# A change to a kernel

A Trainium2 kernel in raw Bass. Each change is traced through the code before it is run; then its result is given, and at the end why.

## The inputs

From the reference program:

~~~python
kernel_name = 'mk_metaformer_d1_conv_nhwc1024_r4_0f139f'
~~~

The reference program's inputs, by name, type and shape:

~~~text
x: float32 [8, 16, 16, 256]
L0_conv_Wq: float32 [256, 256]
L0_conv_bq: float32 [256]
L0_conv_Wk: float32 [256, 256]
L0_conv_bk: float32 [256]
L0_conv_Wv: float32 [256, 256]
L0_conv_bv: float32 [256]
L0_conv_Wo: float32 [256, 256]
L0_conv_bo: float32 [256]
L0_conv_sigma: float32 [1]
L0_ffn_wg: float32 [256, 8]
L0_ffn_w1: float32 [8, 256, 1024]
L0_ffn_w2: float32 [8, 1024, 256]
~~~

## The kernel

This version passes the check below. Parts that the changes do not touch are left out, as marked.

~~~python
import numpy as np
from contextlib import ExitStack
import concourse.bass as bass
from concourse import mybir
B, HH, WW, D = 8, 16, 16, 256
TB = HH * WW
N = B * TB
P = 128
DC = D // P
NT = N // P
E, F = 8, 1024
CAP = N // E
FC = F // P
EPS_C, EPS_T = 1e-6, 1e-5
EXTRA = E + 2
COL_LOGIT, COL_MEAN, COL_TOK = D, D + E, D + E + 1
VW = D + EXTRA
RW = E * VW
MW = VW + E
# ... lines 20 to 22 left out
EARLY = B - 2
# ... lines 24 to 53 left out
        self.eng, self.sem, self.n = eng, sem, 0
# ... lines 55 to 61 left out
def build(nc, x, Wq, bq, Wk, bk, Wv, bv, Wo, bo, sigma, wg, w1, w2, tables_in, eye, tokens, slots, out):
# ... lines 63 to 65 left out
    with ctx:
        def sb(name, shape, dt=f32):
            return ctx.enter_context(nc.sbuf_tensor(name, shape, dt))
        def bank(name):
            return ctx.enter_context(nc.psum_tensor(name, [P, 512], f32))
        def sem(name):
            return ctx.enter_context(nc.semaphore(name))
# ... lines 73 to 78 left out
        ident = ident_sb[:, :]
        token = sb("token", [P, NT])
        ones = sb("ones", [P, P], bf16)
        w1_in_sb, w2_in_sb = sb("w1_in_sb", [P, DC, F]), sb("w2_in_sb", [P, FC, D])
        wq_sb, wk_sb, wv_sb, wo_sb = (w2_in_sb[:, DC * n:DC * (n + 1), :] for n in range(4))
        bq_sb, bv_sb, bo_cols = sb("bq_sb", [P, DC]), sb("bv_sb", [P, DC]), sb("bo_cols", [P, DC])
        bv_wide, bo_wide = sb("bv_wide", [P, DC, P]), sb("bo_wide", [P, DC, P])
        ones_wide = sb("ones_wide", [P, P])
        bo_sb = sb("bo_sb", [P, D])
        wg_sb = sb("wg_sb", [P, DC, E])
        sigma_sb = sb("sigma_sb", [P, 1])
        decay = sb("decay", [P, 2])
        mask_row, mask_col = sb("mask_row", [P, P]), sb("mask_col", [P, 2 * TB])
        a_high, a_low = (sb(f"a_{n}", [P, DC, D], f32r) for n in ("high", "low"))
        woT = sb("woT", [P, DC, VW])
        m_high, m_low = (sb(f"m_{n}", [P, DC, MW], f32r) for n in ("high", "low"))
        wgc = sb("wgc", [P, DC, EXTRA])
        ow = sb("ow", [P, EXTRA])
        qbias = sb("qbias", [P, DC])
        obias = sb("obias", [P, D])
        scrap = sb("scrap", [P, 1])
        minus_half = sb("minus_half", [P, NT])
        sl_sb = sb("sl", [P, NT * VW])
        sl = sl_sb[:, :].rearrange("p (t r) -> p t r", t=NT)
        x_sb = sl_sb[:, 0:NT * D].rearrange("p (t d) -> p t d", t=NT)
        stats = sb("stats", [P, NT, 6])
# ... lines 105 to 114 stand in the diff
        esum, einv = ([sb(f"{n}{j}", [P, 4]) for j in range(2)] for n in ("esum", "einv"))
        ratio = sb("ratio", [P, 2])
        pT = sb("pT", [P, 2, TB])
        row = [sb(f"row{j}", [P, 2, VW]) for j in range(2)]
        row_last, slot_last = sb("row_last", [P, 2, VW]), sb("slot_last", [P, 2], i32)
        lmax, rmax = sb("lmax", [P, 2]), sb("rmax", [P, 2])
        ranked = sb("ranked", [P, 2, E])
        chosen = sb("chosen", [P, 2, E], bf16)
        both = sb("both", [P, E], bf16)
        before = [sb(f"before{j}", [P, E], bf16) for j in range(2)]
        counted, loc = sb("counted", [P, 2, E]), sb("loc", [P, 2])
        place_of = [sb(f"place_of{j}", [P, 2]) for j in range(2)]
        slot = [sb(f"slot{j}", [P, 2], i32) for j in range(2)]
        empty = sb("empty", [P, VW])
        ss_g, var_g, rstd_g, gsum, ginv, gate_g = (sb(n, [P, NT]) for n in ("ss_g", "var_g", "rstd_g", "gsum", "ginv", "gate_g"))
        lmax_g, shift_g = [sb(f"lmax_g{j}", [P, 2]) for j in range(2)], [sb(f"shift_g{j}", [P, 2, E]) for j in range(2)]
        exp_g = [sb(f"exp_g{j}", [P, 2, E]) for j in range(2)]
        xs = [sb(f"xs{j}", [P, 2, D]) for j in range(2)]
        xg_high, xg_low = ([sb(f"xg_{n}{j}", [P, DC, CAP], f32r) for j in range(2)] for n in ("high", "low"))
        w1_high, w1_low = ([sb(f"w1_{n}{j}", [P, DC, F], f32r) for j in range(2)] for n in ("high", "low"))
        w2_high, w2_low = ([sb(f"w2_{n}{j}", [P, FC, D], f32r) for j in range(2)] for n in ("high", "low"))
        h_high, h_low = ([sb(f"h_{n}{j}", [P, FC, CAP], f32r) for j in range(2)] for n in ("high", "low"))
        y = [sb(f"y{j}", [P, 2, D]) for j in range(2)]
        goal = [sb(f"goal{j}", [P, 2], i32) for j in range(2)]
        xn2, onehot, sl_early = [xn, s_col], [y[0], e_col], sl[:, 0:2, :]
        place_row = bv_wide[:, :, :].rearrange("p a b -> p (a b)")
        square_g = [[pT[:, 0, :], pT[:, 1, :]], [b[:, :, :].rearrange("p a b -> p (a b)") for b in (e_row, s_row)]]
        def two_banks(name):
            return ctx.enter_context(nc.psum_tensor(name, [P, 2, 512], f32))
        def halves(a):
            return a.rearrange("p (a b) -> p a b", a=2)
        bank_xT, bank_q, bank_s, bank_pT = (bank(f"bank_{n}") for n in ("xT", "q", "s", "pT"))
        ps_xT, ps_q, ps_s, ps_pT = (halves(b[:, :]) for b in (bank_xT, bank_q, bank_s, bank_pT))
        ps_v, ps_o = two_banks("banks_v"), two_banks("banks_o")
        ps_count = halves(ps_v[:, 0, MW:MW + 2 * E])
        ps_count_late = halves(bank_xT[:, 0:2 * E])
        ps_x0 = [ps_q[:, 0, :], ps_s[:, 0, :]]
        ps_s_last = [ps_s[:, 0, :], ps_xT[:, 1, :]]
        ps_pT_last = [ps_pT, ps_q]
        ps_wgsum, ps_qbias, ps_obias, ps_ow = bank_pT[:, 0:E], bank_pT[:, E:E + DC], ps_o[:, 1, 0:D], ps_o[:, 1, D:VW]
        ps_wo_wgc = ps_o[:, 0, 0:DC * EXTRA].rearrange("p (a b) -> p a b", a=DC)
        ps_h = [ps_xT, ps_q, ps_s, halves(ps_v[:, 0, :])]
        ps_y = [halves(ps_v[:, 1, :]), ps_pT]
        ps_gT = [halves(ps_o[:, j, :]) for j in range(2)]
        ps_y_last = [ps_gT[0][:, 0, :], ps_y[1][:, 1, :]]
        const_in, eye_in, weights_in, wv_in, small_in, wg_in, token_in = (sem(n) for n in (
            "const_in", "eye_in", "weights_in", "wv_in", "small_in", "wg_in", "token_in"))
        bq_in, rows_in = sem("bq_in"), sem("rows_in")
        x_in = [sem(f"x_in{j}") for j in range(len(X_GROUPS))]
        w1_in, w2_in = sem("w1_in"), sem("w2_in")
        w1_high_ready, w1_split, w2_high_ready, w2_split = (sem(n) for n in ("w1_high_ready", "w1_split", "w2_high_ready", "w2_split"))
        first_w2_low = sem("first_w2_low")
        row_free, y_free = sem("row_free"), sem("y_free")
        slots_in = [sem(f"slots_in{j}") for j in range(3)]
        x2_stored, x2_stored_last = [sem(f"x2_stored{j}") for j in range(2)], sem("x2_stored_last")
        row_sent, row_sent_last = [sem(f"row_sent{j}") for j in range(2)], sem("row_sent_last")
        y_sent = [sem(f"y_sent{j}") for j in range(2)]
        slots_empty, empty_ready = sem("slots_empty"), sem("empty_ready")
        ones_ready = sem("ones_ready")
        wide_ready = sem("wide_ready")
        setup_step = sem("setup_step")
        fold_a, fold_wo, fold_m = sem("fold_a"), sem("fold_wo"), sem("fold_m")
        qbias_made, wgsum_made, wo_wgc_made, obias_made = (sem(n) for n in ("qbias_made", "wgsum_made", "wo_wgc_made", "obias_made"))
        a_high_ready, a_ready, wo_ready, m_high_ready, m_ready, b_ready = (sem(n) for n in (
            "a_high_ready", "a_ready", "wo_ready", "m_high_ready", "m_ready", "b_ready"))
        gate_m_high_ready = sem("gate_m_high_ready")
        wgc_ready, wo_wgc_ready, qbias_ready = sem("wgc_ready"), sem("wo_wgc_ready"), sem("qbias_ready")
        var_ready, rstd_ready, nmr_ready, std_ready = (sem(n) for n in ("var_ready", "rstd_ready", "nmr_ready", "std_ready"))
        xn_ready, xb_ready = sem("xn_ready"), sem("xb_ready")
        xT_made, xT_high_ready, xT_ready = sem("xT_made"), sem("xT_high_ready"), sem("xT_ready")
        q_made, q_high_ready, q_ready = sem("q_made"), sem("q_high_ready"), sem("q_ready")
        s_made, top_ready = sem("s_made"), sem("top_ready")
        v_made, v_ready, pre_ready = sem("v_made"), sem("v_ready"), sem("pre_ready")
        e_ready, u_ready = sem("e_ready"), sem("u_ready")
        pT_made, pT_ready = sem("pT_made"), sem("pT_ready")
        o_made, x2_ready = sem("o_made"), sem("x2_ready")
        before_ready = sem("before_ready")
        chosen_ready, count_made, count_read, slot_ready = (sem(n) for n in ("chosen_ready", "count_made", "count_read", "slot_ready"))
        token_ready = sem("token_ready")
        xn2_ready, onehot_ready, xs0_ready, x0_made = sem("xn2_ready"), sem("onehot_ready"), sem("xs0_ready"), sem("x0_made")
        early_in, place_in = sem("early_in"), sem("place_in")
# ... lines 196 to 206 left out
        out_view = out_rows.rearrange("(t p) d -> p t d", p=P)
        slot_rows = slots.rearrange("n (e r) -> (n e) r", e=E)
        slots_view = slots.rearrange("(q p) (e r) -> p e q r", p=P, e=E)[:, :, 0:2, :]
        w1_view = w1.rearrange("e (c p) f -> e p c f", p=P)
        w2_view = w2.rearrange("e (c p) d -> e p c d", p=P)
        def matrix(w):
            return w.rearrange("(c p) d -> p c d", p=P)
        def tiles(i):
            return slice(2 * i, 2 * i + 2)
# ... lines 216 to 221 left out
        def row_of(i):
            return row_last if i == B - 1 else row[i % 2]
# ... lines 224 to 228 left out
            return (slots_in[1 - e], 16) if e < 2 else (slots_in[2], 16 * (E - 2))
        def w1_piece(n):
            return n // 2, slice((n % 2) * (F // 2), (n % 2 + 1) * (F // 2))
        @block.sync
        def _(sp):
            def load_x(g):
                a, b = X_GROUPS[g]
                sp.dma_start(x_sb[:, a:b, :], x_view[:, a:b, :]).then_inc(x_in[g], 16)
            sp.dma_start(wk_sb, matrix(Wk)).then_inc(weights_in, 16)
            load_x(0)
            load_x(1)
            with nc.allow_non_contiguous_dma(reason="bias columns of 128"):
                sp.dma_start(bq_sb[:, :], bq.rearrange("(c p) -> p c", p=P)).then_inc(bq_in, 16)
                sp.dma_start(wg_sb[:, :, :], wg.rearrange("(c p) e -> p c e", p=P)).then_inc(wg_in, 16)
                sp.dma_start(wv_sb, matrix(Wv)).then_inc(wv_in, 16)
                for columns, b in ((bv_sb, bv), (bo_cols, bo)):
                    sp.dma_start(columns[:, :], b.rearrange("(c p) -> p c", p=P)).then_inc(small_in, 16)
            sp.dma_start(table_in[:, :], tables_in).then_inc(const_in, 16)
            load_x(2)
            sp.dma_start(w1_in_sb[:, :, :], w1_view[0]).then_inc(w1_in, 16)
            for g in range(3, len(X_GROUPS)):
                load_x(g)
            sp.dma_start(token[:, :], tokens[:, 0:NT]).then_inc(token_in, 16)
            sp.sem_inc(row_free, 4)
            sp.wait_ge(xT_made, 1)
            sp.wait_ge(empty_ready, 1)
            for e in range(E):
                sp.dma_start(slots_view[:, e, :, :], empty[:, None, :].to_broadcast([P, 2, VW])).then_inc(slots_empty, 16)
            sp.wait_ge(m_ready, 1)
            sp.dma_start(w2_in_sb[:, :, :], w2_view[0]).then_inc(w2_in, 16)
            sp.wait_ge(w1_split, 1)
            sp.dma_start(w1_in_sb[:, :, :], w1_view[1]).then_inc(w1_in, 16)
            sp.wait_ge(b_ready, 1)
            sp.dma_start(place_row, tokens[:, NT:NT + CAP]).then_inc(place_in, 16)
            def store_x2(i):
                j, k = i % 2, i // 2
                sp.wait_ge(x2_ready, 2 * i + 2)
                sp.dma_start(out_view[:, tiles(i), :], row[j][:, :, 0:D]).then_inc(x2_stored[j], 16)
                sp.wait_ge(x2_stored[j], 16 * (k + 1))
# ... lines 268 to 281 stand in the diff
                sp.dma_start(sl[:, tiles(e), :], slots_view[:, e, :, :]).then_inc(slots_in[group], 16)
            load_slots(1, 0)
            sp.wait_ge(xs0_ready, 1)
# ... lines 285 to 300 stand in the diff
                sp.wait_ge(y_sent[j], 32 * (E // 2))
        @block.gpsimd
        def _(pool):
            nc.gpsimd.memset(empty[:, :], 0.0).then_inc(token_ready, 1)
            pool.wait_ge(token_ready, 1)
            nc.gpsimd.memset(empty[:, COL_TOK:COL_TOK + 1], float(NOWHERE)).then_inc(empty_ready, 1)
            nc.gpsimd.dma_start(sigma_sb[:, :], sigma[None, :].to_broadcast([P, 1])).then_inc(rows_in, 16)
            nc.gpsimd.dma_start(bo_sb[:, :], bo[None, :].to_broadcast([P, D])).then_inc(rows_in, 16)
            def first_rstd(g):
                a, b = X_GROUPS[g]
                pool.wait_ge(var_ready, g + 1)
                nc.gpsimd.tensor_tensor(rstd[:, a:b], var_eps[:, a:b], minus_half[:, a:b], ALU.pow).then_inc(rstd_ready, 1)
                pool.wait_ge(rstd_ready, g + 1)
                nc.gpsimd.tensor_tensor(nmr[:, a:b], minus_mean[:, a:b], rstd[:, a:b], ALU.mult).then_inc(nmr_ready, 1)
                nc.gpsimd.tensor_tensor(std[:, a:b], var_eps[:, a:b], rstd[:, a:b], ALU.mult).then_inc(std_ready, 1)
            for g in range(2):
                first_rstd(g)
            pool.wait_ge(ones_ready, 1)
            pool.wait_ge(small_in, 32)
            bv_cols_wide, bo_cols_wide = (b[:, :].unsqueeze(2).to_broadcast([P, DC, P]) for b in (bv_sb, bo_cols))
            nc.gpsimd.tensor_tensor(bv_wide[:, :, :], bv_cols_wide, bv_cols_wide, ALU.add)
            nc.gpsimd.tensor_tensor(bo_wide[:, :, :], bo_cols_wide, ones_wide[:, :].unsqueeze(1).to_broadcast([P, DC, P]),
                                    ALU.mult).then_inc(wide_ready, 1)
            first_rstd(2)
            first_rstd(3)
            pool.wait_ge(w1_high_ready, DC)
            nc.gpsimd.tensor_tensor(w1_low[0][:, :, :], w1_in_sb[:, :, :], w1_high[0][:, :, :].bitcast(f32), ALU.subtract).then_inc(w1_split, 1)
            first_rstd(4)
            pre = Chain(pool, pre_step)
            def pre_residual(i):
                j = i % 2
                own = xb[j][:, :, COL_LOGIT:COL_LOGIT + E]
                pool.wait_ge(v_ready, i + 1)
                pool.wait_ge(std_ready, x_group(i) + 1)
                wait(pool, x2_ready, 2 * (i - 1))
                pre.mark(nc.gpsimd.tensor_tensor(own, v_sb[j][:, :, VW:MW], std[:, tiles(i)].unsqueeze(2).to_broadcast([P, 2, E]), ALU.mult))
                nc.gpsimd.tensor_tensor(xb[j][:, :, COL_MEAN], minus_mean[:, tiles(i)], ow[:, E:E + 1].to_broadcast([P, 2]), ALU.add)
                nc.gpsimd.tensor_copy(xb[j][:, :, COL_TOK], token[:, tiles(i)])
                pre.done()
                nc.gpsimd.tensor_tensor(own, own, ow[:, None, 0:E].to_broadcast([P, 2, E]), ALU.add).then_inc(pre_ready, 1)
            def x_and_bias(i):
                pool.wait_ge(xT_high_ready, min(i + 2, B))
                wait(pool, x2_ready, 2 * (i - 1))
                nc.gpsimd.tensor_tensor(xb[i % 2][:, :, 0:D], x_sb[:, tiles(i), :],
                                        obias[:, None, :].to_broadcast([P, 2, D]), ALU.add).then_inc(xb_ready, 1)
            def scatter_rows(i):
                wait_apart(pool, slot_ready, i + 1, pool_passed)
                for t in range(2):
                    nc.gpsimd.indirect_dma_start(
                        slot_rows, bass.IndirectOffsetOnAxis(ap=slot_of(i)[:, t:t + 1].bitcast(u32), axis=0),
                        row_of(i)[:, t, :], None, bounds_check=E * N - 1, oob_is_err=False).then_inc(
                            row_sent_last if i == B - 1 else row_sent[i % 2], 16)
            def second_w1_low(n):
                c, part = w1_piece(n)
                pool.wait_ge(w1_high_ready, DC + n + 1)
                step = nc.gpsimd.tensor_tensor(w1_low[1][:, c, part], w1_in_sb[:, c, part], w1_high[1][:, c, part].bitcast(f32), ALU.subtract)
                if n == 3:
                    step.then_inc(w1_split, 1)
            pool.wait_ge(b_ready, 1)
            x_and_bias(0)
            pool.wait_ge(token_in, 16)
            pre_residual(0)
            x_and_bias(1)
            first_rstd(5)
            pool.wait_ge(slots_empty, 16 * E)
            for i in range(2, B):
                pre_residual(i - 1)
                x_and_bias(i)
                if i in W1_TURNS:
                    second_w1_low(i - W1_TURNS[0])
                scatter_rows(i - 2)
            pre_residual(B - 1)
            pool.wait_ge(early_in, 16)
            scatter_rows(B - 2)
            scatter_rows(B - 1)
            def split_w2(e, parts):
# ... lines 377 to 384 stand in the diff
                nc.gpsimd.tensor_scalar(var_g[:, own], ss_g[:, own], 1.0 / D, EPS_T, ALU.mult, ALU.add).then_inc(var_g_ready, 1)
                pool.wait_ge(var_g_ready, turn)
                nc.gpsimd.tensor_tensor(rstd_g[:, own], var_g[:, own], minus_half[:, 0:2], ALU.pow).then_inc(rstd_g_ready, 1)
            def scatter_y(e):
                j = e % 2
                pool.wait_ge(goal_ready, e + 1)
                for c in range(2):
                    if e == E - 1 or c == 0:
                        wait_apart(pool, y_ready[j], e // 2 + 1 + c, pool_passed)
                    nc.gpsimd.indirect_dma_start(
                        out_rows, bass.IndirectOffsetOnAxis(ap=goal[j][:, c:c + 1].bitcast(u32), axis=0),
                        y[j][:, c, :], None, bounds_check=N - 1, oob_is_err=False).then_inc(y_sent[j], 16)
# ... lines 397 to 408 stand in the diff
                if e + 3 < E:
                    slot_rstd(e + 3, e + 4)
                scatter_y(e)
            scatter_y(E - 1)
        @block.tensor
        def _(pe):
            def product(out_ap, lhs, rhs, columns, rows):
                for c in range(DC):
                    step = nc.tensor.matmul(out_ap, lhs[:, c, columns], rhs[:, c, rows], start=c == 0, stop=c == DC - 1)
                return step
            def three_passes(out_ap, stationary, moving, last="moving", before_last=None, before_pair=None):
                n = len(stationary)
                for c in range(n):
                    (a_h, a_l), (b_h, b_l) = stationary[c], moving[c]
                    second = (a_h, b_l) if last == "stationary" else (a_l, b_h)
                    if before_pair and c % 2 == 0:
                        before_pair(c // 2)
                    nc.tensor.matmul(out_ap, a_h, b_h, start=c == 0, stop=False)
                    nc.tensor.matmul(out_ap, *second, start=False, stop=False)
                if before_last:
                    before_last()
                for c in range(n):
                    (a_h, a_l), (b_h, b_l) = stationary[c], moving[c]
                    third = (a_l, b_h) if last == "stationary" else (a_h, b_l)
                    step = nc.tensor.matmul(out_ap, *third, start=False, stop=c == n - 1)
# ... lines 434 to 460 left out
            def values(i):
# ... lines 462 to 464 left out
                for t in range(2):
                    step = three_passes(ps_v[:, t, 0:MW], [(xT_high[j][:, c, chunk[t]], xT_low[j][:, c, chunk[t]]) for c in range(DC)],
# ... lines 467 to 475 left out
            def attention_out(i, t):
                pe.wait_ge(pT_ready, 2 * i + (t + 1 if i == B - 1 else 2))
                pe.wait_ge(v_ready, i + 1)
                wait(pe, x2_ready, 2 * (i - 1) + t + 1)
                if i == 0:
                    pe.wait_ge(b_ready, 1)
                for c in range(2):
                    step = nc.tensor.matmul(ps_o[:, t, 0:VW], pT[:, c, t * P:(t + 1) * P], v_sb[i % 2][:, c, 0:VW], start=c == 0, stop=c == 1)
# ... lines 484 to 500 left out
            def fold_values():
# ... lines 502 to 504 left out
                for d in range(DC):
                    step = product(ps_v[:, d, 0:VW], wv_sb, woT, chunk[d], whole)
                step.then_inc(fold_m, 1)
            def fold_biases():
                pe.wait_ge(wide_ready, 1)
                for c in range(DC):
                    nc.tensor.matmul(ps_o[:, 1, 0:VW], bv_wide[:, c, :], woT[:, c, :], start=c == 0, stop=False)
# ... lines 512 to 595 left out
            def hidden(e):
                j = e % 2
                pe.wait_ge(w1_split, e + 1)
                pe.wait_ge(gT_ready, e + 1)
                for q in range(FC // 2):
                    wait(pe, h_split, (FC // 2) * (e - 1) + q + 1)
                    for u in range(2):
                        f = slice((2 * q + u) * P, (2 * q + u + 1) * P)
                        step = three_passes(ps_h[q][:, u, :], [(w1_high[j][:, c, f], w1_low[j][:, c, f]) for c in range(DC)],
                                            [(xg_high[j][:, c, :], xg_low[j][:, c, :]) for c in range(DC)],
                                            before_last=(lambda: pe.wait_ge(xg_split, e + 1)) if q == u == 0 else None)
                    step.then_inc(h_made, 1)
            def expert_out(e):
                j, last = e % 2, e == E - 1
                pe.wait_ge(w2_split, e + 1)
                if e == 0:
                    pe.wait_ge(first_w2_low, 1)
                else:
                    pe.wait_ge(h_split, (FC // 2) * (e + 1))
                for t in range(2):
                    own = slice(t * P, (t + 1) * P)
                    step = three_passes(ps_y_last[t] if last else ps_y[j][:, t, :],
                                        [(h_high[j][:, f, own], h_low[j][:, f, own]) for f in range(FC)],
                                        [(w2_high[j][:, f, :], w2_low[j][:, f, :]) for f in range(FC)],
# ... lines 620 to 623 left out
            hidden(0)
            expert_out(0)
            hidden(1)
            gather_T(2)
            for e in range(1, E - 1):
                hidden(e + 1)
# ... lines 630 to 635 left out
        def _(act):
# ... lines 637 to 654 left out
                for d in range(DC):
                    step = nc.scalar.activation(qT_high[:, d, :], ps_q[:, d, :], ACT.Identity, bias=qbias[:, d:d + 1])
                step.then_inc(q_high_ready, 1)
            def transposed_prob(i):
                wait(act, o_made, 2 * i)
                act.wait_ge(pT_made, 2 * i + 2)
                nc.scalar.activation(pT[:, :, :], ps_pT, ACT.Copy).then_inc(pT_ready, 2)
            def transposed_prob_tile(i, t):
                wait(act, o_made, 2 * i)
                act.wait_ge(pT_made, 2 * i + t + 1)
                own = slice(t * P, (t + 1) * P)
                nc.scalar.activation(pT[:, :, own], pT_of(i, t)[:, :, own], ACT.Copy).then_inc(pT_ready, 1)
            def exponentials(i):
                j = i % 2
                wait(act, pT_made, 2 * i)
                for t in range(2):
                    act.wait_ge(top_ready, 4 * i + 2 * t + 2)
                    nc.scalar.activation(e_col[:, t, :], s_col[:, t, :], ACT.Exp, bias=ntop[:, t, 0:1], scale=-1.0, accum_out=esum[j][:, t:t + 1])
                    nc.scalar.activation(e_row[:, t, :], s_row[:, t, :], ACT.Exp, bias=ntop[:, t, 1:2], scale=-1.0,
                                         accum_out=esum[j][:, 2 + t:3 + t]).then_inc(e_ready, 1)
            def values(i):
                act.wait_ge(v_made, i + 1)
                wait(act, pre_ready, i - 1)
                nc.scalar.activation(v_sb[i % 2][:, :, :], ps_v[:, :, 0:MW], ACT.Copy).then_inc(v_ready, 1)
            def second_w1_high(n):
                c, part = w1_piece(n)
                act.wait_ge(w1_in, 32)
                nc.scalar.activation(w1_high[1][:, c, part], w1_in_sb[:, c, part], ACT.Copy).then_inc(w1_high_ready, 1)
            def split_w(high, loaded, raw, ready, e, which=range(2)):
                act.wait_ge(loaded, 16 * (e + 1))
                parts = raw.shape[1] // 2
                for part in which:
                    half = slice(part * parts, (part + 1) * parts)
                    nc.scalar.activation(high[e % 2][:, half, :], raw[:, half, :], ACT.Copy).then_inc(ready, 1)
# ... lines 689 to 695 stand in the diff
            act.wait_ge(fold_wo, 1)
            nc.scalar.activation(woT[:, :, 0:D], ps_s, ACT.Copy).then_inc(wo_ready, 1)
            normalised_x(1)
            act.wait_ge(wgc_ready, 1)
            nc.scalar.activation(m_high[:, :, VW:MW], wgc[:, :, 0:E], ACT.Copy).then_inc(gate_m_high_ready, 1)
            act.wait_ge(qbias_ready, 1)
            query(0)
            split_w1(0)
            transposed_x(1)
            act.wait_ge(fold_m, 1)
            nc.scalar.activation(m_high[:, :, 0:VW], ps_v[:, :, 0:VW], ACT.Copy).then_inc(m_high_ready, 1)
            exponentials(0)
            query(1)
            normalised_x(2)
            values(0)
            for i in range(1, B - 1):
                transposed_x(i + 1)
                if i + 2 < B:
                    normalised_x(i + 2)
                transposed_prob(i - 1)
                exponentials(i)
                query(i + 1)
                if i + 1 in W1_TURNS:
                    second_w1_high(i + 1 - W1_TURNS[0])
                if i == B - 2:
                    split_w2(0, which=[0])
                values(i)
            split_w2(0, which=[1])
# ... lines 724 to 728 left out
            def centred(rows, target, t):
                return nc.scalar.activation(target[:, t, :], rows[:, t, 0:D], ACT.Identity, bias=rows[:, t, COL_MEAN:COL_MEAN + 1])
            act.wait_ge(xT_made, B)
            for t in range(2):
                act.wait_ge(x2_ready, 2 * (B - 2) + t + 1)
                centred(row[0], xn, t).then_inc(xn2_ready, 1)
            for t in range(2):
                act.wait_ge(x2_ready, 2 * (B - 1) + t + 1)
                centred(row_last, s_col, t).then_inc(xn2_ready, 1)
            act.dma_start(out_view[:, tiles(B - 1), :], row_last[:, :, 0:D]).then_inc(x2_stored_last, 16)
            act.wait_ge(early_in, 16)
            for t in range(2):
                step = centred(sl_early, xs[0], t)
            step.then_inc(xs0_ready, 1)
            for c in range(DC):
                act.wait_ge(x0_made, c + 1)
                step = nc.scalar.activation(xg_high[0][:, c, :], ps_x0[c], ACT.Copy)
            step.then_inc(gT_ready, 1)
            def slot_squares(e, turn):
                act.wait_ge(*slots_landed(e))
                wait(act, ss_g_ready, turn - 2)
                for t in range(2):
                    r = 2 * e + t
                    step = nc.scalar.activation(square_g[turn % 2][t], sl[:, r, 0:D], ACT.Square, bias=sl[:, r, COL_MEAN:COL_MEAN + 1], accum_out=ss_g[:, r:r + 1])
                step.then_inc(ss_g_ready, 1)
            def slot_exps(e, turn):
                act.wait_ge(shift_g_ready, turn)
                act.wait_ge(rstd_g_ready, turn)
                wait(act, gsum_ready, turn - 2)
                for t in range(2):
                    r = 2 * e + t
                    step = nc.scalar.activation(exp_g[turn % 2][:, t, :], shift_g[e % 2][:, t, :], ACT.Exp, scale=rstd_g[:, r:r + 1], accum_out=gsum[:, r:r + 1])
                step.then_inc(gsum_ready, 1)
            def gathered_T(e):
                act.wait_ge(gT_made, e)
                nc.scalar.activation(xg_high[e % 2][:, :, :], ps_gT[e % 2], ACT.Copy).then_inc(gT_ready, 1)
            def hidden(e, part):
# ... lines 766 to 772 stand in the diff
            slot_squares(0, 2)
# ... lines 774 to 795 stand in the diff
        def _(dve):
            setup = Chain(dve, setup_step)
            nc.vector.memset(ones_wide[:, :], 1.0).then_inc(ones_ready, 1)
            nc.vector.memset(minus_half[:, :], -0.5)
            nc.vector.memset(before[0][:, :], 0.0)
            nc.vector.memset(wgc[:, :, E:E + 1], -1.0 / D)
            nc.vector.memset(wgc[:, :, E + 1:EXTRA], 0.0)
            setup.mark(nc.vector.memset(ones[:, :], 1.0))
            def first_norm(g):
                a, b = X_GROUPS[g]
                dve.wait_ge(x_in[g], 16)
                for i in range(a, b):
                    setup.mark(nc.vector.bn_stats(stats[:, i, :], x_sb[:, i, :]))
                setup.done()
                for i in range(a, b):
                    setup.mark(nc.vector.bn_aggr(mean_var[:, i, :], stats[:, i, :]))
                setup.done()
                nc.vector.tensor_scalar(minus_mean[:, a:b], mean_var[:, a:b, 0], -1.0, None, ALU.mult)
                nc.vector.tensor_scalar(var_eps[:, a:b], mean_var[:, a:b, 1], EPS_C, None, ALU.add).then_inc(var_ready, 1)
            def low_part(low, exact, high):
                return nc.vector.tensor_tensor(low, exact, high.bitcast(f32), ALU.subtract)
            def x_low(i):
                dve.wait_ge(xT_high_ready, i + 1)
                low_part(xT_low[i % 2][:, :, :], ps_xT, xT_high[i % 2][:, :, :]).then_inc(xT_ready, 1)
            def query_low(i):
                dve.wait_ge(q_high_ready, i + 1)
                for d in range(DC):
                    step = nc.vector.scalar_tensor_tensor(qT_low[:, d, :], ps_q[:, d, :], qbias[:, d:d + 1],
                                                          qT_high[:, d, :].bitcast(f32), ALU.add, ALU.subtract)
# ... lines 825 to 838 left out
            setup.done(nc.vector.scalar_tensor_tensor(wgc[:, :, 0:E], ps_wgsum.unsqueeze(1).to_broadcast([P, DC, E]), -1.0 / D,
# ... lines 840 to 842 left out
            nc.vector.scalar_tensor_tensor(a_low[:, :, :], ps_q, -1.0, a_high[:, :, :].bitcast(f32), ALU.mult, ALU.subtract).then_inc(a_ready, 1)
# ... lines 844 to 847 left out
            nc.vector.tensor_copy(woT[:, :, D:VW], ps_wo_wgc).then_inc(wo_wgc_ready, 1)
            masks()
            dve.wait_ge(gate_m_high_ready, 1)
            low_part(m_low[:, :, VW:MW], wgc[:, :, 0:E], m_high[:, :, VW:MW])
# ... lines 852 to 876 left out
            def residual(i, t):
# ... lines 878 to 884 left out
                nc.vector.scalar_tensor_tensor(row_of(i)[:, t, :], ps_o[:, t, 0:VW], einv[j][:, t:t + 1], xb[j][:, t, :],
                                               ALU.mult, ALU.add).then_inc(x2_ready, 1)
            route = Chain(dve, route_step)
            def choose(i):
                logits = row_of(i)[:, :, COL_LOGIT:COL_LOGIT + E]
                dve.wait_ge(x2_ready, 2 * i + 2)
# ... lines 891 to 896 left out
            def place(i, target):
# ... lines 898 to 901 left out
                nc.vector.tensor_tensor(counted[:, :, :], ps_count_late if i >= EARLY else ps_count, chosen[:, :, :], ALU.mult).then_inc(count_read, 1)
# ... lines 903 to 907 left out
                return nc.vector.scalar_tensor_tensor(target[:, :], loc[:, :], float(E), rmax[:, :], ALU.mult, ALU.subtract)
# ... lines 909 to 926 left out
            low_part(m_low[:, :, 0:VW], ps_v[:, :, 0:VW], m_high[:, :, 0:VW]).then_inc(m_ready, 1)
# ... lines 928 to 957 left out
            def first_w2_piece(n):
                dve.wait_ge(w2_high_ready, 2)
                part = slice(n * FC // 4, (n + 1) * FC // 4)
                return nc.vector.tensor_tensor(w2_low[0][:, part, :], w2_in_sb[:, part, :], w2_high[0][:, part, :].bitcast(f32), ALU.subtract)
            def slot_shift(e):
                dve.wait_ge(*slots_landed(e))
                logits = sl[:, tiles(e), COL_LOGIT:COL_LOGIT + E]
                gate.done(nc.vector.tensor_reduce(lmax_g[e % 2][:, :], logits, axis=AX.X, op=ALU.max))
                nc.vector.tensor_tensor(shift_g[e % 2][:, :, :], logits, wide(lmax_g[e % 2][:, :]), ALU.subtract).then_inc(shift_g_ready, 1)
            gate = Chain(dve, gate_step)
            def gathered(e):
                dve.wait_ge(*slots_landed(e))
                for t in range(2):
                    r = 2 * e + t
                    step = nc.vector.tensor_scalar(xs[e % 2][:, t, :], sl[:, r, 0:D], sl[:, r, COL_MEAN:COL_MEAN + 1], None, ALU.add)
                step.then_inc(xs_ready, 1)
            def gathered_low(e):
                dve.wait_ge(gT_ready, e + 1)
                nc.vector.tensor_tensor(xg_low[e % 2][:, :, :], ps_gT[e % 2], xg_high[e % 2][:, :, :].bitcast(f32), ALU.subtract).then_inc(xg_split, 1)
            def split_w1(e, which=range(DC)):
                for c in which:
                    dve.wait_ge(w1_high_ready, w1_high_count(e) + c + 1)
                    step = nc.vector.tensor_tensor(w1_low[e % 2][:, c, :], w1_in_sb[:, c, :], w1_high[e % 2][:, c, :].bitcast(f32), ALU.subtract)
                if c == DC - 1:
                    step.then_inc(w1_split, 1)
            def hidden_low(e, part=range(FC // 2)):
                j = e % 2
                for q in part:
                    dve.wait_ge(h_high_ready, (FC // 2) * e + q + 1)
                    nc.vector.scalar_tensor_tensor(h_low[j][:, 2 * q:2 * q + 2, :], ps_h[q], 0.0,
                                                   h_high[j][:, 2 * q:2 * q + 2, :].bitcast(f32), ALU.max, ALU.subtract).then_inc(h_split, 1)
            def output_rows(e, turn):
                j, last = e % 2, e == E - 1
                dve.wait_ge(gsum_ready, turn)
                gate.done(nc.vector.reciprocal(ginv[:, tiles(e)], gsum[:, tiles(e)]))
                gate.done(nc.vector.tensor_tensor(gate_g[:, tiles(e)], ginv[:, tiles(e)], rstd_g[:, tiles(e)], ALU.mult))
                dve.wait_ge(y_free, e + 1)
                nc.vector.tensor_copy(goal[j][:, :], sl[:, tiles(e), COL_TOK]).then_inc(goal_ready, 1)
                for t in range(2):
                    if last or t == 0:
                        dve.wait_ge(y_made, e + 1 + t)
                    r = 2 * e + t
                    step = nc.vector.scalar_tensor_tensor(y[j][:, t, :], ps_y_last[t] if last else ps_y[j][:, t, :], gate_g[:, r:r + 1],
                                                          sl[:, r, 0:D], ALU.mult, ALU.add)
                    if last or t == 1:
                        step.then_inc(y_ready[j], 1)
            first_w2_piece(2)
            for c in range(DC):
                dve.wait_ge(gT_ready, 1)
                step = nc.vector.tensor_tensor(xg_low[0][:, c, :], ps_x0[c], xg_high[0][:, c, :].bitcast(f32), ALU.subtract)
            step.then_inc(xg_split, 1)
            hidden_low(0, [0])
# ... lines 1010 to 1033 stand in the diff
        "L0_conv_bo", "L0_conv_sigma", "L0_ffn_wg", "L0_ffn_w1", "L0_ffn_w2"]
def kernel(**inputs):
    import concourse.bacc as bacc
    from concourse.bass_utils import run_bass_kernel_spmd
    nc = bacc.Bacc("TRN2", target_bir_lowering=False, num_devices=1)
    arrays, args = {}, []
    table, ident, token = shape_constants()
    for name, a in [(n, inputs[n]) for n in _INS] + [("tables", table), ("eye", ident), ("tokens", token)]:
        a = np.ascontiguousarray(a)
        arrays[f"in_{name}"] = a
        args.append(nc.dram_tensor(f"in_{name}", a.shape, mybir.dt.from_np(a.dtype), kind="ExternalInput").ap())
    slots = nc.dram_tensor("slots", [N, RW], mybir.dt.float32, kind="Internal").ap()
    out = nc.dram_tensor("out_0", [B, HH, WW, D], mybir.dt.float32, kind="ExternalOutput").ap()
    build(nc, *args, slots, out)
    r = run_bass_kernel_spmd(nc, [arrays], core_ids=[0])
    return r.results[0]["out_0"]
~~~

## The check

Each version is built for the chip and then run in the instruction-level simulator with its race detector on. The run must end, and the outputs must be finite and agree with the reference within bounds. A version can fail by a data race, a semaphore race, a deadlock, NaN or inf, wrong values, a read of memory that it has not written, or a refusal by the build. The simulator fills memory that was never written with NaN and refuses most reads of bytes that still belong to an earlier tile.

## Change 1, to the kernel above

~~~diff
--- before.py
+++ after.py
@@ -105,10 +105,12 @@
         mean_var = sb("mean_var", [P, NT, 2])
         var_eps, minus_mean, rstd, nmr, std = (sb(n, [P, NT]) for n in ("var_eps", "minus_mean", "rstd", "nmr", "std"))
         xn = sb("xn", [P, 2, D])
-        xb = [sb(f"xb{j}", [P, 2, VW]) for j in range(2)]
+        vx = sb("vx", [P, 4 * (MW + VW)])
+        xb = [vx[:, 4 * MW + 2 * VW * j:4 * MW + 2 * VW * (j + 1)].rearrange("p (t r) -> p t r", t=2) for j in range(2)]
+        v_sb = [vx[:, 2 * MW * j:2 * MW * (j + 1)].rearrange("p (t r) -> p t r", t=2) for j in range(2)]
+        w2_raw = [w2_in_sb[:, :, :], vx[:, 0:FC * D].rearrange("p (c d) -> p c d", c=FC)]
         xT_high, xT_low = ([sb(f"xT_{n}{j}", [P, DC, TB], f32r) for j in range(2)] for n in ("high", "low"))
         qT_high, qT_low = (sb(f"qT_{n}", [P, DC, TB], f32r) for n in ("high", "low"))
-        v_sb = [sb(f"v_sb{j}", [P, 2, MW]) for j in range(2)]
         s_row, s_col = sb("s_row", [P, 2, P]), sb("s_col", [P, 2, TB])
         ntop = sb("ntop", [P, 2, 2])
         e_row, e_col = sb("e_row", [P, 2, P]), sb("e_col", [P, 2, TB])
@@ -268,14 +270,19 @@
                 sp.sem_inc(row_free, 1)
                 sp.wait_ge(row_sent[j], 32 * (k + 1))
                 sp.sem_inc(row_free, 1)
-            for i in range(EARLY):
+            for i in range(EARLY - 1):
                 store_x2(i)
+            sp.wait_ge(x2_ready, 2 * EARLY)
+            sp.dma_start(out_view[:, tiles(EARLY - 1), :], row[1][:, :, 0:D]).then_inc(x2_stored[1], 16)
+            sp.wait_ge(w1_split, 2)
+            sp.dma_start(w1_in_sb[:, :, :], w1_view[2]).then_inc(w1_in, 16)
+            for j in range(2):
+                sp.wait_ge(row_sent[j], 32 * (EARLY // 2))
             sp.dma_start(sl_early, slots_view[:, 0, :, :]).then_inc(early_in, 16)
             sp.wait_ge(x2_ready, 2 * (B - 1))
             sp.dma_start(out_view[:, tiles(B - 2), :], row[0][:, :, 0:D]).then_inc(x2_stored[0], 16)
-            sp.wait_ge(early_in, 16)
-            sp.wait_ge(w1_split, 2)
-            sp.dma_start(w1_in_sb[:, :, :], w1_view[2]).then_inc(w1_in, 16)
+            sp.wait_ge(x2_ready, 2 * B)
+            sp.dma_start(w2_raw[1], w2_view[1]).then_inc(w2_in, 16)
             sp.wait_ge(row_sent[0], 32 * (B // 2))
             sp.wait_ge(row_sent_last, 32)
             def load_slots(e, group):
@@ -285,16 +292,15 @@
             load_slots(0, 1)
             for e in range(2, E):
                 load_slots(e, 2)
-            sp.wait_ge(w2_split, 1)
-            sp.wait_ge(first_w2_low, 1)
-            sp.dma_start(w2_in_sb[:, :, :], w2_view[1]).then_inc(w2_in, 16)
             sp.sem_inc(y_free, 2)
             for e in range(2, E):
+                sp.wait_ge(w2_split, e - 1)
+                if e == 2:
+                    sp.wait_ge(first_w2_low, 1)
+                sp.dma_start(w2_raw[e % 2], w2_view[e]).then_inc(w2_in, 16)
                 if e < E - 1:
                     sp.wait_ge(w1_split, e + 1)
                     sp.dma_start(w1_in_sb[:, :, :], w1_view[e + 1]).then_inc(w1_in, 16)
-                sp.wait_ge(w2_split, e)
-                sp.dma_start(w2_in_sb[:, :, :], w2_view[e]).then_inc(w2_in, 16)
                 sp.wait_ge(y_sent[e % 2], 32 * (e // 2))
                 sp.sem_inc(y_free, 1)
             for j in range(2):
@@ -377,8 +383,9 @@
                 for part in parts:
                     pool.wait_ge(w2_high_ready, 2 * e + part + 1)
                     half = slice(part * FC // 2, (part + 1) * FC // 2)
-                    step = nc.gpsimd.tensor_tensor(w2_low[e % 2][:, half, :], w2_in_sb[:, half, :], w2_high[e % 2][:, half, :].bitcast(f32), ALU.subtract)
-                step.then_inc(w2_split, 1)
+                    step = nc.gpsimd.tensor_tensor(w2_low[e % 2][:, half, :], w2_raw[e % 2][:, half, :], w2_high[e % 2][:, half, :].bitcast(f32), ALU.subtract)
+                if part == 1 or e == 0:
+                    step.then_inc(w2_split, 1)
             def slot_rstd(e, turn):
                 own = tiles(e)
                 pool.wait_ge(ss_g_ready, turn)
@@ -397,12 +404,13 @@
             split_w2(0, [0])
             slot_rstd(1, 1)
             slot_rstd(0, 2)
+            split_w2(1, [0])
             slot_rstd(2, 3)
             for j in range(2):
                 pool.wait_ge(x2_stored[j], 16 * (B // 2 - j))
             pool.wait_ge(x2_stored_last, 16)
             scatter_y(0)
-            split_w2(1, range(2))
+            split_w2(1, [1])
             slot_rstd(3, 4)
             for e in range(1, E - 1):
                 split_w2(e + 1, range(2))
@@ -689,7 +697,7 @@
             def split_w1(e, **which):
                 split_w(w1_high, w1_in, w1_in_sb, w1_high_ready, e, **which)
             def split_w2(e, **which):
-                split_w(w2_high, w2_in, w2_in_sb, w2_high_ready, e, **which)
+                split_w(w2_high, w2_in, w2_raw[e % 2], w2_high_ready, e, **which)
             act.wait_ge(fold_a, 1)
             nc.scalar.activation(a_high[:, :, :], ps_q, ACT.Copy, scale=-1.0).then_inc(a_high_ready, 1)
             transposed_x(0)
@@ -766,7 +774,9 @@
                 for q in part:
                     act.wait_ge(h_made, (FC // 2) * e + q + 1)
                     nc.scalar.activation(h_high[e % 2][:, 2 * q:2 * q + 2, :], ps_h[q], ACT.Relu).then_inc(h_high_ready, 1)
-            hidden(0, range(4))
+            hidden(0, [0, 1])
+            split_w2(1, which=[0])
+            hidden(0, [2, 3])
             split_w1(2, which=[0])
             slot_squares(1, 1)
             gathered_T(1)
@@ -774,22 +784,24 @@
             split_w1(2, which=[1])
             slot_exps(1, 1)
             slot_exps(0, 2)
+            hidden(1, [0, 1])
             slot_squares(2, 3)
-            hidden(1, [0, 1])
-            split_w2(1, which=[0])
             hidden(1, [2, 3])
             gathered_T(2)
             split_w2(1, which=[1])
             slot_squares(3, 4)
             for e in range(1, E - 1):
-                if e + 1 < E:
-                    slot_exps(e + 1, e + 2)
-                hidden(e + 1, [0, 1])
-                split_w2(e + 1)
+                hidden(e + 1, [0])
+                if e + 2 < E:
+                    split_w1(e + 2, which=[0])
+                slot_exps(e + 1, e + 2)
+                hidden(e + 1, [1])
+                if e + 2 < E:
+                    split_w1(e + 2, which=[1])
                 hidden(e + 1, [2, 3])
                 if e + 2 < E:
                     gathered_T(e + 2)
-                    split_w1(e + 2)
+                split_w2(e + 1)
                 if e + 3 < E:
                     slot_squares(e + 3, e + 4)
         @block.vector
@@ -1010,24 +1022,29 @@
             first_w2_piece(3).then_inc(first_w2_low, 1)
             hidden_low(0, [1, 2, 3])
             gathered(1)
-            split_w1(2, which=[0])
             slot_shift(1)
             slot_shift(0)
+            split_w1(2, which=[0])
             gathered_low(1)
             gathered(2)
             split_w1(2, which=[1])
+            hidden_low(1, [0, 1])
             output_rows(0, 2)
-            hidden_low(1)
+            hidden_low(1, [2, 3])
             gathered_low(2)
             for e in range(1, E - 1):
                 slot_shift(e + 1)
                 if e + 2 < E:
                     gathered(e + 2)
-                    hidden_low(e + 1)
+                hidden_low(e + 1, [0])
+                if e + 2 < E:
+                    split_w1(e + 2, which=[0])
+                hidden_low(e + 1, [1])
+                if e + 2 < E:
+                    split_w1(e + 2, which=[1])
+                hidden_low(e + 1, [2, 3])
+                if e + 2 < E:
                     gathered_low(e + 2)
-                    split_w1(e + 2)
-                else:
-                    hidden_low(e + 1)
                 output_rows(e, 1 if e == 1 else e + 1)
             output_rows(E - 1, E)
 _INS = ["x", "L0_conv_Wq", "L0_conv_bq", "L0_conv_Wk", "L0_conv_bk", "L0_conv_Wv", "L0_conv_bv", "L0_conv_Wo",
~~~

### Trace

**Step 1. The diff, hunk by hunk.**
- Buffers: `xb` and `v_sb` become views of `vx` [P, 4*(MW+VW)]. `w2_raw[0]` is `w2_in_sb`, and `w2_raw[1]` is `vx[:, 0:2048]`.
- SP, first part: `store_x2` runs for 0..4. Store 5 is issued inline. `w1_view[2]` is issued before `sl_early`. `w2_view[1]` goes to `w2_raw[1]` after `x2_ready` 16.
- SP, second part: the old wait and load for `w2_view[1]` are removed. The loop issues `w2_view[e]` after `w2_split` e-1, plus `first_w2_low` at e=2.
- Pool: `split_w2` reads `w2_raw`. `w2_split` rises only at part 1 or e=0. Expert 1 is split in two calls.
- ACT: `split_w2` reads `w2_raw[e % 2]`. Hidden, W1, W2, exps and squares work is reordered.
- DVE: `split_w1`, `hidden_low` and `output_rows` are interleaved differently.

**Step 2. Sizes of the views.** VW = 256+10 = 266 and MW = 274. `vx` has 4*540 = 2160 floats. `v_sb[0]` is 0..548, `v_sb[1]` 548..1096, `xb[0]` 1096..1628 and `xb[1]` 1628..2160. The old tensors held 2*532 + 2*548 = 2160 floats, so space is unchanged. FC*D = 2048 fits. The views are fp32 SBUF with contiguous rows and are legal for ACT, DVE, Pool and DMA.

**Step 3. Does the load into `vx` overwrite live data?** It covers both `v_sb` and most of `xb`. SP waits `x2_ready` 2*B = 16, the last residual. That residual reads `ps_o`, which `attention_out(7, t)` forms from `v_sb`, and reads `xb[1]`. Its exact waits are left out at 878 to 884. Pool's read of `v_sb` ends in `pre_ready`, and the residual adds the `xb` it produced. No later printed user of `v_sb` or `xb` exists, so nothing printed contradicts the reuse.

**Step 4. The early store and `row_free`.** Tile pair 5 is stored from `row[1]` without the two `row_free` increments. Pair 7 uses `row_last`, so `row[1]` is not rewritten. Pair 6 uses `row[0]`, freed by `store_x2(4)`. The count reaches 4+10 = 14; the matching wait is left out. `x2_stored[1]` gets 3*16 = 48, and Pool waits 16*(4-1) = 48. Before `sl_early`, `row_sent[j]` must reach 96, which is three pairs of two scatters for each j.

**Step 5. `w1_in`.** `w1_view[2]` waits `w1_split` 2, so Pool has read piece 3 after ACT waited `w1_in` 32. Load 1 has therefore landed before load 2 is issued. In the loop, `w1_view[e+1]` waits `w1_split` e+1, which means expert e was split. One W1 load is in flight at a time, and its count is unambiguous.

**Step 6. `w2_in`, expert 0.** ACT's `split_w2(0, which=[0])` waits `w2_in` 16 before `values(6)`. `values(6)` gives `v_ready` 7, which `attention_out(6)` needs. Hence `x2_ready` 16 comes after that wait, and load 1 cannot help meet it. This one is sound.

**Step 7. `w2_in`, expert 1.** Can load 2 be in flight while load 1 is? SP issues load 1 after `x2_ready` 16. It then waits `row_sent[0]`, `row_sent_last`, `xs0_ready`, and at e=2 `sp.wait_ge(w2_split, e - 1)`, which is 1, and `first_w2_low` 1.
- `w2_split` 1 comes from Pool's `split_w2(0, [0])`, since `part == 1 or e == 0` holds at e=0. It reads only expert 0.
- `first_w2_low` comes from DVE's `first_w2_piece(3)`, which waits `w2_high_ready` 2, again expert 0. The DVE work before it is `hidden_low(0, [0])`, needing `h_high_ready` 1. ACT does that before its `split_w2(1, which=[0])`.
- `xs0_ready` concerns the early slots only.

None of these follows a wait on `w2_in` 32. Nothing orders the completion of load 1 before the issue of load 2.

**Step 8. What the consumer waits for.** `split_w` does `act.wait_ge(loaded, 16 * (e + 1))`, so expert 1 needs 32. The base is 16 from load 0. Loads 1 and 2 each add up to 16, one per SDMA engine. With 10 from load 1 and 6 from load 2, the value is 32 while part of `w2_raw[1]` has not landed. Does the SP queue keep them apart? The Trainium skill, DMA: Bandwidth & Descriptors, says that completion is not FIFO per issuing engine, and that two DMAs in flight sharing a semaphore can satisfy such a wait early. So different increments can meet the wait, and ACT could read bytes of `w2_raw[1]` still being written.

**Step 9. Did the old code have this?** Load 1 followed `w2_split` 1. Load 2 waited `w2_split` 2, which needed both parts of expert 1 split and thus `w2_in` 32 observed. The removed `sp.wait_ge(w2_split, e)` carried that order.

**Step 10. A middle and the last trip.** At e=3, SP waits `w2_split` 2, so expert 1 has been split, then issues load 3 while load 2 may be pending. The intervening `w1_split` 3 and `y_sent[0]` 32 concern W1 and `scatter_y(0)`, not load 2. ACT's wait for 48 is equally ambiguous. At e=7, `w2_split` 6 covers expert 5 only, with load 6 possibly pending.

**Step 11. Overwrites of raw W2.** Load 2 goes to `w2_in_sb`. Pool read half 0 (`w2_split` 1), DVE read quarters 2 and 3 (`first_w2_low`), and ACT's reads precede `w2_high_ready` 2. Load 3 into `vx` waits `w2_split` 2, raised after part 1 of expert 1. The buffers themselves are protected; only the count is not.

**Step 12. Deadlock.** ACT `hidden(0, [0, 1])` then `split_w2(1, [0])` needs load 1, which SP issued without needing expert work. DVE runs `hidden_low(1, [0, 1])` before `output_rows(0, 2)`. ACT does both exps before `hidden(1)`, so `gsum_ready` 2 arrives. For `split_w1(4)` at ACT e=2, SP must pass `y_sent[0]` 32. That needs `output_rows(0)`, already done by DVE, and Pool's `scatter_y(0)`. `y_sent[1]` 32 follows `output_rows(1)`, whose PE work `expert_out(1)` comes after `hidden(2)`. No cycle appears.

**Step 13. Rewritten split buffers.** `split_w1(3, [0])` writes `w1_high[1]` after ACT's `hidden(2, [0])` saw `h_made` 9. PE had then finished `hidden(1)`. `split_w2(e+1)` follows `hidden(e+1)`, which PE runs after `expert_out(e-1)`. Both are ordered.

**Step 14. Weighing.** The space, aliasing and progress checks show no fault in the printed lines. The shared `w2_in`, with two unordered loads in flight, is present on the program's ordering whatever the timing. The early read of `w2_raw[1]` is its consequence. The forecast is that the detector reports a semaphore race on the `w2_in` wait; a data race report on the same bytes is the second possibility.

Verdict before the run: it fails with a semaphore race (chance of passing: 7 in 100).

### Result

The version failed with a semaphore race.

~~~text
SemaphoreRace: SP (I-139) increments semaphore 116:w2_in from 32 to 48 and is not ordered after Activation (I-2296)'s wait for it >= 32, which can be met by SP (I-124) (incremented it to 32) and also by this update: on hardware the wait may pass after either.
~~~

## Trying a fix

Steps 7 and 8 found it: I-124 is load 1, taking `w2_in` to 32; I-139 is load 2, taking it to 48; I-2296 is ACT's wait for 32. A repair must order load e after the landing of load e-1, at every trip (step 10).

~~~diff
--- before.py
+++ after.py
@@ -298,4 +298,5 @@
                 if e == 2:
                     sp.wait_ge(first_w2_low, 1)
+                sp.wait_ge(w2_in, 16 * e)
                 sp.dma_start(w2_raw[e % 2], w2_view[e]).then_inc(w2_in, 16)
                 if e < E - 1:
~~~

Before load e, loads 0 to e-1 give exactly 16*e, so SP's new wait orders each later increment after all that ACT's wait counts. Load e-1 is already issued and needs no engine to finish, so no cycle arises. Both raw buffers and the early loads stay. The remaining risk is a hidden fault in left-out lines: the `row_free` waits or the residual's waits that protect `vx`. Chance of passing: 88 in 100.

The patched version passed the check.

The run confirms that SP's wait orders the loads for the detector; the patched version was not run on a chip. It cures the fault but adds more order than needed. "A repair must order load e after the landing of load e-1" is too strong: one semaphore per raw buffer would also do. Two W2 loads can no longer overlap, and SP's later W1 load stands behind the wait. Both raw buffers stay.

## Why change 1 failed

An increment that a wait did not count is safe when it is ordered after that wait, or after the increments that the wait counted. The DMA page of the Trainium skill shows why either order is needed: completion is not FIFO per issuing engine, and two DMAs in flight on one semaphore can fill its count early. Before the change `sp.wait_ge(w2_split, e)` gave the first order. On a chip Activation could copy parts of `w2_raw[1]` that had not landed, depending on timing (not run).

The trace in hindsight. Steps 7 and 8 decided it and hold: what SP waits for before load 2 concerns only expert 0's W2 split, the early slots and the scattered rows, while Activation's wait for expert 1 counts load 1. Step 9 correctly names the lost wait, and step 10 carries the fault to the later trips.

Step 3 rested on the unprinted residual waits, step 4 on the unprinted `row_free` wait, step 12 on the unprinted rest of the PE loop, and so did step 13 for the place of `expert_out(e-1)`. The patched version keeps the `vx` aliasing and the new engine order, so its pass settles those doubts for the simulator only. It showed no second fault.

To carry over. When a single-buffered load becomes double-buffered, check for each wait on the load semaphore whether the next load on that semaphore can be issued before the wait has passed and before the counted loads have landed; buffers protected against overwriting do not protect a shared count.
